# A change to a kernel

A Trainium2 kernel in Tile. Each change is traced through the code before it is run; then its result is given, and at the end why.

## The kernel

This version passes the check below. Parts that the changes do not touch are left out, as marked.

~~~python
import math
from contextlib import ExitStack
import concourse.bass as bass
import concourse.tile as tile
from concourse import mybir
from concourse.bass import ts
from concourse.masks import make_identity
from concourse._compat import with_exitstack
FP = mybir.dt.float32
I32 = mybir.dt.int32
AF = mybir.ActivationFunctionType
ALU = mybir.AluOpType
AX = mybir.AxisListType
PSUM = bass.MemoryType.PSUM
P = 128
EPS = 1e-5
L2_EPS = 1e-12
HEADS = 16
SCALE = 16.0
# ... lines 20 to 37 left out
):
    nc = tc.nc
    B, N, D = x.shape
    DC = D // P
    T = B * N
    NT = T // P
    TPB = N // P
    HID = wq.shape[1]
    DH = HID // HEADS
    QB = 512
    QT = QB // P
    NBLK = T // QB
    NJ = N // P
    PAIR = 2
    E = router.shape[1]
    I2 = w1.shape[2]
    I = I2 // 2
    FC = E * I // P
    IR = I - P
    TOP = 2
    SETS = ((0, (NBLK - 1) * QT), ((NBLK - 1) * QT, NT))
    FULL = -((E * (P - 1) - TOP * SETS[0][1] * P) // P)
    ONES = TOP * SETS[0][1] + E
    ALL = (TOP * NT * P + E * (P - 1)) // P
    PARTS = 3
    xt = x.rearrange("b (t p) d -> p (b t) d", p=P)
    ot = out.rearrange("b (t p) d -> p (b t) d", p=P)
    const = ctx.enter_context(tc.tile_pool(name="const", bufs=1))
    keep = ctx.enter_context(tc.tile_pool(name="keep", bufs=1))
    xs = keep.tile([P, NT, D], FP, name="xs")
    WEIGHT, TO, BATCH, ROW = D, D + 1, D + 2, D + 4
    rows = keep.tile([P, NT, ROW], FP, name="rows")
    hT = rows[:, :, :D].rearrange("p t (c q) -> p t c q", q=P)
# ... lines 71 to 73 left out
    place_i = keep.tile([P, NT, TOP], I32, name="place_i")
    second_to = keep.tile([P, NT], I32, name="second_to")
    at_w1 = keep.tile([P, ALL], I32, name="at_w1")
    at_w2 = keep.tile([P, ALL], I32, name="at_w2")
    wkv_sb = const.tile([P, DC, 2 * DH], FP, name="wkv_sb")
    wq_sb = const.tile([P, DC, HID], FP, tag="wq", name="wq_sb")
    wout_sb = const.tile([P, HEADS, D], FP, name="wout_sb")
    rt_sb = const.tile([P, DC, E], FP, name="rt_sb")
    cT_sb = const.tile([P, DC, B], FP, name="cT_sb")
    gn_col = const.tile([P, DC], FP, name="gn_col")
    wmod_sb = keep.tile([P, DC, 6 * D], FP, tag="w1", name="wmod_sb")
# ... lines 85 to 94 stand in the diff
    nc.sync.dma_start(out=wq_sb[:, :, :QB], in_=wq_in[:, :, :QB])
    for t in range(QT, TPB):
        nc.sync.dma_start(out=xs[:, t, :], in_=xt[:, t, :])
    nc.sync.dma_start(out=wq_sb[:, :, QB:], in_=wq_in[:, :, QB:])
    nc.sync.dma_start(out=wmod_sb[:, :, 2 * D :], in_=wmod_in[:, :, 2 * D :])
    nc.sync.dma_start(out=xs[:, TPB:, :], in_=xt[:, TPB:, :])
    nc.sync.dma_start(out=wout_sb, in_=wout.rearrange("(h p) n -> p h n", p=P))
    nc.sync.dma_start(out=rt_sb, in_=router.rearrange("(c p) e -> p c e", p=P))
    ident = const.tile([P, P], FP, name="ident")
    make_identity(nc, ident)
    ones = const.tile([P, P], FP, name="ones")
    nc.vector.memset(ones, 1.0)
    before = const.tile([P, P], FP, name="before")
    nc.gpsimd.affine_select(
# ... lines 109 to 119 stand in the diff
    gb = const.tile([P, B, D], FP, name="gb")
    one_cb = const.tile([P, D], FP, name="one_cb")
    sb = const.tile([P, D], FP, name="sb")
    latest = {}
    def rsqrt(out, src, scale, add):
        nc.gpsimd.tensor_scalar(out, src, scale, add, ALU.mult, ALU.add)
        latest["pool"] = nc.gpsimd.tensor_tensor(
            out, out, minus_half[:, : out.shape[1]], ALU.pow
        ).ins
    def statistics(pool, rows, n, name):
        mv = pool.tile([P, QT, 2], FP, tag="mv", name=f"mv_{name}")[:, :n, :]
        for i, row in enumerate(rows):
            st = pool.tile([P, 6], FP, tag="st", name=f"st_{name}_{i}")
            nc.vector.bn_stats(st, row)
            nc.vector.bn_aggr(mv[:, i, :], st)
        rs = pool.tile([P, QT], FP, tag="rs", name=f"rs_{name}")[:, :n]
        rsqrt(rs, mv[:, :, 1], 1.0, EPS)
        return mv, rs
# ... lines 138 to 140 left out
    class Scattered:
        def __init__(self, name):
            self.name, self.all = name, []
        def alone(self, ins, reason, keep=()):
            tc.declare_no_dep(ins, group=self.name, keep=keep, reason=reason)
            tc.add_to_no_dep_group(self.name, ins)
        def add(self, ins):
            self.alone(ins.ins, "each writes rows of its own")
            self.all.append(ins.ins)
        def read(self, ins, n):
            assert n <= len(self.all)
            self.alone(ins.ins, "the others write other rows", self.all[:n])
            for s in self.all[:n]:
                tc.add_manual_dep(
                    ins.ins,
                    s.name,
                    mybir.DependencyInfo(mybir.DependencyClass.Sync, mybir.DependencyReason.DATA),
                    reason="reads what they wrote",
# ... lines 159 to 165 stand in the diff
        work = attn.enter_context(tc.tile_pool(name="work", bufs=2))
        small = attn.enter_context(tc.tile_pool(name="small", bufs=4))
        ps_s = attn.enter_context(tc.tile_pool(name="ps_s", bufs=3, space=PSUM))
        ps_o = attn.enter_context(tc.tile_pool(name="ps_o", bufs=2, space=PSUM))
        ps_m = attn.enter_context(tc.tile_pool(name="ps_m", bufs=3, space=PSUM))
        gout_bc = work.tile([P, QT, D], FP, tag="proj", name="gout_bc", bufs=1)[:, 0, :]
        nc.sync.dma_start(out=gout_bc, in_=g_out.partition_broadcast(P))
        sc = small.tile([P, DC, B], FP, tag="sc", name="sc", bufs=1)
# ... lines 174 to 176 left out
        def mod_row(b, lo, n, name):
            ps = ps_m.tile([P, 2 * D], FP, tag="mm", name=f"{name}_{b}")
# ... lines 179 to 187 left out
        def modulate_in(b):
            ps = mod_row(b, 0, 2 * D, "s_c")
            nc.vector.tensor_scalar(one_ca[:, b, :], ps[:, D:], 1.0, None, ALU.add)
            nc.scalar.copy(sa[:, b, :], ps[:, :D])
        def gate(dst, b, lo, name):
            ps = mod_row(b, lo, D, name)
# ... lines 194 to 200 left out
        def gate_a(b):
            gate(gg[:, b, :], b, 2 * D, "ga")
            nc.vector.tensor_tensor(gg[:, b, :], gg[:, b, :], gout_bc, ALU.mult)
        def gate_b(b):
            gate(gb[:, b, :], b, 5 * D, "gb")
        def modulate_moe(b):
            ps = mod_row(b, 3 * D, 2 * D, "s_b")
            nc.vector.tensor_scalar(one_cb, ps[:, D:], 1.0, None, ALU.add)
            nc.scalar.copy(sb, ps[:, :D])
        def tables():
# ... lines 211 to 216 stand in the diff
                nc.vector.tensor_copy(rows[:, :, TO].bitcast(I32), second_to)
                nc.vector.tensor_scalar(second_to, second_to, 1, None, ALU.add)
                for b in range(B):
                    nc.vector.memset(rows[:, b * TPB : (b + 1) * TPB, BATCH:], float(b))
# ... lines 221 to 236 left out
        def load_w2():
            w2s = const.tile([P, E, 2, D], FP, tag="wq", name="w2s")
            w2_in = w2.rearrange("(e i) n -> i e n", i=I)
            nc.gpsimd.memset(w2s[:, :, 1, :], 0.0)
            nc.sync.dma_start(out=w2s[:, :, 0, :], in_=w2_in[:P])
            nc.sync.dma_start(out=w2s[:IR, :, 1, :], in_=w2_in[P:])
            w1_at.append(w2s)
# ... lines 244 to 258 stand in the diff
            b = t // TPB
            nc.vector.scalar_tensor_tensor(
                h, xs[:, t, :], mv[:, i, 0:1], one_ca[:, b, :], ALU.subtract, ALU.mult
            )
            nc.vector.scalar_tensor_tensor(
                h, h, rs[:, i : i + 1], sa[:, b, :], ALU.mult, ALU.add
            )
        def norm_again(t, h, mv, rs, i):
            z = work.tile([P, D], FP, tag="z", name=f"z_{t}")
            nc.vector.tensor_scalar(
# ... lines 269 to 283 stand in the diff
                    kv.rearrange("p a d -> p (a d)"),
                    hT[:, t, c, :],
                    wkv_sb[:, c, :],
# ... lines 287 to 300 stand in the diff
                kn_of[tiles[i]] = kn
        def prep_norm(t):
            mv, rs = statistics(small, [xs[:, t, :]], 1, f"p{t}")
            h = work.tile([P, D], FP, tag="h", name=f"h_{t}")
            norm_in(t, h, mv, rs, 0)
# ... lines 306 to 312 stand in the diff
            nc.scalar.copy(kT[:, ts(t, P)], kp)
        HG = QB // DH
        NG = HEADS // HG
        CW = P // HG
        class Queries:
# ... lines 318 to 324 stand in the diff
                q = pool.tile([P, HG, DH], FP, tag=tag, name=f"q_{self.blk}_{i}_{g}")
                for c in range(DC):
                    nc.tensor.matmul(
                        q.rearrange("p h d -> p (h d)"),
                        hT[:, self.blk * QT + i, c, :],
                        wq_sb[:, c, ts(g, QB)],
                        start=(c == 0),
                        stop=(c == DC - 1),
                    )
                self.made.append((g, i, normalised(q, HG, SCALE, f"q{self.blk}_{i}_{g}")))
            def turn(self, only_act=False):
                g, i, qn = self.made.pop(0)
                tp = ps_m.tile([P, HG, P], FP, tag="mm", name=f"qp_{self.blk}_{i}_{g}")
# ... lines 338 to 351 stand in the diff
            b = blk * QB // N
            sums, outs, probs = {}, {}, {}
# ... lines 354 to 362 stand in the diff
            def gather(h, j):
                p = probs.pop((h, j))
                if j == 0:
                    outs[h] = ps_o.tile([P, QB], FP, tag="o", name=f"o_{blk}_{h}")
                    sums[h] = work.tile(
# ... lines 368 to 376 stand in the diff
                if j == NJ - 1:
                    nc.scalar.copy(q.head(h), outs.pop(h))
            def close(h0):
                den = ps_m.tile([P, QB], FP, tag="mm", name=f"den_{blk}_{h0}")
                for i in range(HG):
# ... lines 382 to 427 left out
            ps = [ps_m.tile([P, D], FP, tag="mm", name=f"pr_{blk}_{i}") for i in range(2)]
# ... lines 429 to 437 left out
                ps = ps_m.tile([P, D], FP, tag="mm", name=f"pr_{blk}_{i}")
# ... lines 439 to 443 left out
        class Settle:
# ... lines 445 to 476 left out
            def turn(self, i):
                t = self.blk * QT + i
                row = rows[:, t, :D]
                mean, rs = self.of_x[i]
                nc.vector.scalar_tensor_tensor(
                    row, xs[:, t, :], mean, one_cb, ALU.subtract, ALU.mult
                )
                nc.vector.scalar_tensor_tensor(row, row, rs, sb, ALU.mult, ALU.add)
                tp = self.psum.tile([P, DC, P], FP, tag=self.tag, name=f"tp2_{t}")
                for c in range(DC):
                    nc.tensor.transpose(tp[:, c, :], row[:, ts(c, P)], ident)
                self.rT[i] = self.wide.tile([P, DC, P], FP, tag="h", name=f"rT_{t}")
                nc.scalar.copy(self.rT[i], tp)
            def logits(self, i):
                rT = self.rT[i]
                lg = self.psum.tile([P, E], FP, tag=self.tag, name=f"lg_{self.blk}_{i}")
                for c in range(DC):
                    nc.tensor.matmul(
                        lg, rT[:, c, :], rt_sb[:, c, :], start=(c == 0), stop=(c == DC - 1)
                    )
                nc.vector.tensor_copy(self.ls[:, i, :], lg)
            def weights(self):
                blk, ls = self.blk, self.ls
                t0 = blk * QT
                def wide(a):
                    return a.unsqueeze(2).to_broadcast([P, QT, E])
                def largest(k):
                    m = self.small.tile([P, QT], FP, tag="m", name=f"m_{blk}_{k}")
                    at = chosen[:, t0 : t0 + QT, k, :]
                    nc.vector.tensor_reduce(m, ls, AX.X, ALU.max)
                    nc.vector.tensor_tensor(at, ls, wide(m), ALU.is_equal)
                    nc.vector.tensor_tensor(
                        at, at, rank.unsqueeze(1).to_broadcast([P, QT, E]), ALU.mult
                    )
                    r = self.small.tile([P, QT], FP, tag="r", name=f"r_{blk}_{k}")
                    nc.vector.tensor_reduce(r, at, AX.X, ALU.max)
                    nc.vector.tensor_tensor(at, at, wide(r), ALU.is_equal)
                    return m, at
# ... lines 515 to 520 stand in the diff
                nc.vector.tensor_scalar(p1, e2, 1.0, None, ALU.add)
                nc.vector.reciprocal(p1, p1)
                nc.vector.tensor_tensor(e2, e2, p1, ALU.mult)
        filled = keep.tile([P, E], FP, name="filled")
        nc.vector.memset(filled, 0.0)
        full = keep.tile([P, E], FP, name="full")
        end = keep.tile([P, PARTS, E], FP, name="end")
        limit = keep.tile([P, E], FP, name="limit")
        below = keep.tile([P, E], FP, name="below")
        above = keep.tile([P, E], FP, name="above")
        def count(blk, work, psum, tag):
            t0 = blk * QT
            n = QT * TOP
            pairs = chosen[:, t0 : t0 + QT].rearrange("p t k e -> p (t k) e")
            ps = psum.tile([P, 2, n, E], FP, tag=tag, name=f"count_{blk}")
            for i, m in enumerate((before, ones)):
                nc.tensor.matmul(
                    ps[:, i].rearrange("p n e -> p (n e)"),
                    m,
                    pairs.rearrange("p n e -> p (n e)"),
# ... lines 541 to 570 stand in the diff
            pairs = chosen[:, t0:t1].rearrange("p t k e -> p (t k) e")
            number = place[:, t0:t1].rearrange("p t k -> p (t k)")
            def of_expert(table, name):
                each = work.tile([P, n, E], FP, tag="h", name=f"each_{name}_{i}")
                nc.vector.tensor_tensor(
                    each, pairs, table.unsqueeze(1).to_broadcast([P, n, E]), ALU.mult
                )
                out = work.tile([P, n], FP, tag="z", name=f"{name}_{i}")
                nc.vector.tensor_reduce(out, each, AX.X, ALU.add)
# ... lines 580 to 592 stand in the diff
            nc.vector.tensor_tensor(
                past,
                counts[:, m0:m1].unsqueeze(2).to_broadcast([P, n, k]),
                end[:, :parts].rearrange("p a e -> p (a e)").unsqueeze(1).to_broadcast([P, n, k]),
                ALU.is_ge,
            )
            owner = work.tile([P, n], FP, tag="z", name=f"owner_{m0}")
            nc.vector.tensor_reduce(owner, past, AX.X, ALU.add)
            nc.vector.tensor_scalar(owner, owner, float(k - 1), None, ALU.min)
            part = work.tile([P, n], FP, tag="h", name=f"part_{m0}")
            for a in range(1, parts):
                nc.vector.tensor_scalar(
                    part, owner, float(E), -float(E), ALU.is_ge, ALU.mult
                )
# ... lines 607 to 617 stand in the diff
            nc.vector.tensor_tensor(
                end[:, 1], end[:, 1], end[:, 0, E - 1 : E].to_broadcast([P, E]), ALU.add
            )
            nc.vector.tensor_scalar(limit, full, float(P), None, ALU.mult)
            nc.vector.tensor_tensor(below, end[:, 0], full, ALU.subtract)
# ... lines 623 to 649 stand in the diff
                out_offset=bass.IndirectOffsetOnAxis(ap=to, axis=0),
                in_=rows[:, t, :],
                in_offset=None,
            )
            into_x.add(ins)
        def scatter_some(k, t, n):
            to = work.tile([P, HG, DH], I32, tag="sq", name=f"to_{k}_{t}", bufs=1)[:, 0, :n]
# ... lines 657 to 662 left out
        def warm(n, name):
            ps = ps_m.tile([P, QB], FP, tag="mm", name=f"warm_{name}")
            for _ in range(n):
                nc.tensor.matmul(
                    ps.rearrange("p (a b) -> p a b", b=P),
                    ones,
                    ones.unsqueeze(1).to_broadcast([P, QB // P, P]),
                    start=True,
# ... lines 671 to 708 stand in the diff
                besides[h * NJ + j].append(lambda: f(*a))
            after = Queries(blk + 1) if blk + 1 < NBLK else None
# ... lines 711 to 729 stand in the diff
                at(4, 4, tables)
                at(5, 3, modulate_moe, 0)
                at(5, 6, modulate_in, 1)
            if blk == 1:
                at(9, 0, clear_sorted)
            if blk == N // QB:
                at(QT + 3, 2, modulate_moe, 1)
# ... lines 737 to 751 left out
            last = attention(blk, q, steps, besides)
            settle = Settle(blk)
# ... lines 754 to 763 left out
            if after is not None:
                settle.all_norms(0, QT)
            q = after
        w1_sb, w2s = w1_at
    with ExitStack() as moe:
        NEXT = 5
        me = moe.enter_context(tc.tile_pool(name="me", bufs=1))
        mg = moe.enter_context(tc.tile_pool(name="mg", bufs=3))
# ... lines 772 to 778 stand in the diff
        TURNS = 3
        acts = [mg.tile([P, 2 * P], FP, name=f"sact_{i}", bufs=1) for i in range(TURNS)]
        for a in acts:
            nc.gpsimd.memset(a[:, I:], 0.0)
        w1_flat = w1_sb.rearrange("p e c i -> p (e c i)")
        w2_flat = w2s.rearrange("p e c d -> p (e c d)")
        last = (E - 1) * DC * I2
# ... lines 786 to 788 left out
        class Sorted:
# ... lines 790 to 798 left out
            def turn(self):
                m = self.m
                tp = ps_t.tile([P, DC, P], FP, tag="t", name=f"xp_{m}")
                for c in range(DC):
                    nc.tensor.transpose(tp[:, c, :], self.x[:, ts(c, P)], ident)
                self.xT = mg.tile([P, DC, P], FP, tag="xT", name=f"xT_{m}")
                nc.scalar.copy(self.xT, tp)
# ... lines 806 to 827 left out
            def turn_back(self):
                m = self.m
                tp = ps_t.tile([P, 2, P], FP, tag="t", name=f"ap_{m}")
                for c in range(2):
                    nc.tensor.transpose(tp[:, c, :], self.act[:, ts(c, P)], ident)
                self.actT = mg.tile([P, 2, P], FP, tag="sactT", name=f"sactT_{m}")
                nc.scalar.copy(self.actT, tp)
            def down(self):
# ... lines 836 to 856 left out
                ins = nc.gpsimd.indirect_dma_start(
# ... lines 858 to 866 left out
            def gates(self):
                if self.m >= ONES:
                    self.gate = gb[:, B - 1, :]
                    return
                self.gate = mg.tile([P, D], FP, tag="gate", name=f"gate_{self.m}")
                nc.vector.scalar_tensor_tensor(
                    self.gate, gb_more, self.x[:, BATCH : BATCH + 1], gb[:, 0, :],
                    ALU.mult, ALU.add,
                )
        def fetch(t):
            y = row_buffer(f"y_{t}").rearrange("p (k d) -> p k d", k=TOP)
            load = nc.sync.dma_start(
                out=y,
                in_=results[TOP * t * P : TOP * (t + 1) * P, :].rearrange(
                    "(p k) d -> p k d", k=TOP
                ),
# ... lines 883 to 909 stand in the diff
            for f in late.get(m, ()):
                f()
            if m < ALL:
# ... lines 913 to 943 stand in the diff
    import concourse.bacc as bacc
    from concourse.bass_utils import run_bass_kernel_spmd
    w2 = np.asarray(inputs["L0_ffn_w2"])
# ... lines 947 to 979 left out
~~~

## The check

Each version is built for the chip and then run in the instruction-level simulator with its race detector on. The run must end, and the outputs must be finite and agree with the reference within bounds. A version can fail by a data race, a semaphore race, a deadlock, NaN or inf, wrong values, a read of memory that it has not written, or a refusal by the build. The simulator fills memory that was never written with NaN and refuses most reads of bytes that still belong to an earlier tile. Tile gives a tile its slot at its first write; tiles of one tag take their slots in the order in which the code first writes them, while other ready work may be reordered; a deadlock over slots is found when the kernel is built.

## Change 1, to the kernel above

~~~diff
--- before.py
+++ after.py
@@ -85,10 +85,8 @@
     wmod_in = wmod.rearrange("(c p) n -> p c n", p=P)
     wq_in = wq.rearrange("(c p) n -> p c n", p=P)
     nc.sync.dma_start(out=cT_sb, in_=cT.rearrange("(c p) b -> p c b", p=P))
-    for t in range(PAIR):
-        nc.sync.dma_start(out=xs[:, t, :], in_=xt[:, t, :])
     nc.sync.dma_start(out=wmod_sb[:, :, : 2 * D], in_=wmod_in[:, :, : 2 * D])
-    for t in range(PAIR, QT):
+    for t in range(QT):
         nc.sync.dma_start(out=xs[:, t, :], in_=xt[:, t, :])
     nc.sync.dma_start(out=gn_col, in_=g_norm.rearrange("(c p) -> p c", p=P))
     nc.sync.dma_start(out=wkv_sb, in_=wkv.rearrange("(c p) n -> p c n", p=P))
@@ -109,11 +107,17 @@
         before, ones, [[1, P]], ALU.is_gt, 0.0, base=0, channel_multiplier=-1
     )
     counts = const.tile([P, ALL], FP, name="counts")
+    in_rows = const.tile([P, NT], FP, name="in_rows")
     minus_half = const.tile([P, QT], FP, name="minus_half")
     nc.vector.memset(minus_half, -0.5)
     euler = const.tile([P, QT], FP, name="euler")
     nc.vector.memset(euler, math.e)
     rank = const.tile([P, E], FP, name="rank")
+    upto = const.tile([P, E, E], FP, name="upto")
+    nc.gpsimd.affine_select(
+        upto, ones[:, : E * E].rearrange("p (e f) -> p e f", f=E), [[1, E], [-1, E]], ALU.is_ge, 0.0,
+        base=0, channel_multiplier=0,
+    )
     one_ca = const.tile([P, B, D], FP, name="one_ca")
     sa = const.tile([P, B, D], FP, name="sa")
     gg = const.tile([P, B, D], FP, name="gg")
@@ -159,7 +163,7 @@
                 )
     into_x = Scattered("into_x")
     into_results = Scattered("into_results")
-    EARLY = 3
+    EARLY = 2
     mx = ctx.enter_context(tc.tile_pool(name="mx", bufs=1))
     with ExitStack() as attn:
         big = attn.enter_context(tc.tile_pool(name="big", bufs=1))
@@ -211,6 +215,7 @@
             with tc.issue_after(latest["pool"]), tc.issue_after(latest["vector"]):
                 nc.gpsimd.iota(at_w1, [[1, ALL]], base=0, channel_multiplier=0)
                 nc.vector.tensor_copy(counts, at_w1)
+                nc.vector.tensor_scalar(in_rows, counts[:, :NT], float(P), None, ALU.mult)
                 for e in range(E):
                     nc.vector.memset(rank[:, e : e + 1], float(E - e))
                 nc.gpsimd.iota(second_to, [[TOP * P, NT]], base=0, channel_multiplier=TOP)
@@ -244,15 +249,19 @@
         kT = big.tile([P, T], FP, name="kT")
         vs = big.tile([P, NT, DH], FP, name="vs")
         def normalised(src, n, scale, name):
+            return scaled(src, n, lengths(src, n, scale, name), name)
+        def lengths(src, n, scale, name):
             sq = work.tile([P, n, DH], FP, tag="sq", name=f"sq_{name}", bufs=1)
             rn = small.tile([P, n], FP, tag="rn", name=f"rn_{name}")
             nc.scalar.activation(sq, src, AF.Square)
             nc.vector.tensor_reduce(rn, sq, AX.X, ALU.add)
             rsqrt(rn, rn, 1.0 / ROOT_SCALE**2, L2_EPS / (scale * ROOT_SCALE) ** 2)
+            return rn
+        def scaled(src, n, rn, name):
             vn = work.tile([P, n, DH], FP, tag=f"vn{n}", name=f"vn_{name}")
-            nc.vector.tensor_tensor(
+            latest["multiplied"] = nc.vector.tensor_tensor(
                 vn, src, rn.unsqueeze(2).to_broadcast([P, n, DH]), ALU.mult
-            )
+            ).ins
             return vn
         z_of, kn_of = {}, {}
         def norm_in(t, h, mv, rs, i):
@@ -269,15 +278,21 @@
                 z, h, mv[:, i, 0:1], rs[:, i : i + 1], ALU.subtract, ALU.mult
             )
             z_of[t] = z
-        def key_value(t, pool, tag):
+        def transposed(t, both):
             z = z_of.pop(t)
             tp = ps_m.tile([P, DC, P], FP, tag="mm", name=f"tp_{t}")
             for c in range(DC):
                 nc.tensor.transpose(tp[:, c, :], z[:, ts(c, P)], ident)
             for c in range(DC):
-                nc.scalar.activation(
-                    hT[:, t, c, :], tp[:, c, :], AF.Copy, scale=gn_col[:, c : c + 1]
-                )
+                if both and c:
+                    nc.vector.tensor_scalar(
+                        hT[:, t, c, :], tp[:, c, :], gn_col[:, c : c + 1], None, ALU.mult
+                    )
+                else:
+                    nc.scalar.activation(
+                        hT[:, t, c, :], tp[:, c, :], AF.Copy, scale=gn_col[:, c : c + 1]
+                    )
+        def key_value(t, pool, tag):
             kv = pool.tile([P, 2, DH], FP, tag=tag, name=f"kv_{t}")
             for c in range(DC):
                 nc.tensor.matmul(
@@ -287,14 +302,17 @@
                     start=(c == 0),
                     stop=(c == DC - 1),
                 )
+            return kv
+        def value(t, kv):
             nc.scalar.copy(vs[:, t, :], kv[:, 1, :])
-            return kv
-        def normalised_keys(tiles, kvs):
+        def key_lengths(tiles, kvs):
             rn = small.tile([P, QT], FP, tag="rn", name=f"rnk_{tiles[0]}")[:, : len(tiles)]
             for i, kv in enumerate(kvs):
                 sq = work.tile([P, HG, DH], FP, tag="sq", name=f"sqk_{tiles[i]}", bufs=1)
                 nc.scalar.activation(sq[:, 0, :], kv[:, 0, :], AF.Square, accum_out=rn[:, i : i + 1])
             rsqrt(rn, rn, 1.0 / ROOT_SCALE**2, L2_EPS / ROOT_SCALE**2)
+            return rn
+        def normalised_keys(tiles, kvs, rn):
             for i, kv in enumerate(kvs):
                 kn = work.tile([P, DH], FP, tag="vn1", name=f"vnk_{tiles[i]}")
                 nc.vector.tensor_scalar(kn, kv[:, 0, :], rn[:, i : i + 1], None, ALU.mult)
@@ -306,7 +324,10 @@
             mv, rs = statistics(small, [h], 1, f"n{t}")
             norm_again(t, h, mv, rs, 0)
         def prep_kv(t):
-            normalised_keys([t], [key_value(t, ps_m, "mm")])
+            transposed(t, False)
+            kv = key_value(t, ps_m, "mm")
+            value(t, kv)
+            normalised_keys([t], [kv], key_lengths([t], [kv]))
         def prep_key(t):
             kp = ps_m.tile([P, P], FP, tag="mm", name=f"kp_{t}")
             nc.tensor.transpose(kp, kn_of.pop(t), ident)
@@ -318,7 +339,7 @@
             def __init__(self, blk):
                 self.blk = blk
                 self.groups = []
-                self.units = [(g, i) for g in range(NG) for i in range(QT)]
+                self.units = [(g, i) for g in range(not blk, NG) for i in range(QT)]
                 self.made = []
             def make(self, pool=ps_m, tag="mm"):
                 g, i = self.units.pop(0)
@@ -338,14 +359,16 @@
                 for j in range(HG):
                     nc.tensor.transpose(tp[:, j, :], qn[:, j, :], ident)
                 if i == 0:
-                    self.groups.append(
-                        big.tile([P, HG, QB], FP, tag="qT", name=f"qT_{self.blk}_{g}", bufs=NG + 1)
-                    )
+                    self.group(g)
                 dst = self.groups[g][:, :, ts(i, P)]
                 if i % 2 and not only_act:
                     nc.vector.tensor_copy(dst, tp)
                 else:
                     nc.scalar.copy(dst, tp)
+            def group(self, g):
+                self.groups.append(
+                    big.tile([P, HG, QB], FP, tag="qT", name=f"qT_{self.blk}_{g}", bufs=NG + 1)
+                )
             def head(self, h):
                 return self.groups[h // HG][:, h % HG, :]
         def attention(blk, q, steps, besides):
@@ -354,9 +377,9 @@
             left = {h: NJ for h in range(HEADS)}
             def score(h, j):
                 s = ps_s.tile([P, QB], FP, tag="s", name=f"s_{blk}_{h}_{j}")
-                nc.tensor.matmul(
+                latest["tensor"] = nc.tensor.matmul(
                     s, kT[:, ts(b * NJ + j, P)], q.head(h), start=True, stop=True
-                )
+                ).ins
                 p = work.tile([P, QB], FP, tag="p", name=f"p_{blk}_{h}_{j}", bufs=4)
                 nc.scalar.activation(p, s, AF.Exp)
                 probs[h, j] = p
@@ -368,9 +391,9 @@
                         [P, QB], FP, tag="sum", name=f"sum_{blk}_{h}", bufs=HG + 1
                     )
                     probs[h] = p
-                nc.tensor.matmul(
+                latest["tensor"] = nc.tensor.matmul(
                     outs[h], vs[:, b * NJ + j, :], p, start=(j == 0), stop=(j == NJ - 1)
-                )
+                ).ins
                 if j:
                     first = probs.pop(h) if j == 1 else sums[h]
                     latest["vector"] = nc.vector.tensor_tensor(sums[h], first, p, ALU.add).ins
@@ -515,6 +538,9 @@
                 m1, at1 = largest(0)
                 nc.vector.scalar_tensor_tensor(ls, at1, FAR, ls, ALU.mult, ALU.add)
                 m2, at2 = largest(1)
+                self.largest = m1, m2
+            def shares(self):
+                t0, (m1, m2) = self.blk * QT, self.largest
                 p1, e2 = rows[:, t0 : t0 + QT, WEIGHT], share[:, t0 : t0 + QT]
                 nc.vector.tensor_tensor(e2, m2, m1, ALU.subtract)
                 nc.gpsimd.tensor_tensor(e2, euler, e2, ALU.pow)
@@ -541,30 +567,37 @@
                     start=True,
                     stop=True,
                 )
+            sums = [
+                work.tile([P, n + 1, E], FP, tag="runs", name=f"runs_{blk}_{i}") for i in range(2)
+            ]
+            nc.vector.tensor_copy(sums[0][:, 0], filled)
+            nc.vector.tensor_copy(sums[0][:, 1:], ps[:, 1])
+            by = 1
+            while by <= n:
+                old, new = sums
+                nc.vector.tensor_tensor(new[:, by:], old[:, by:], old[:, : n + 1 - by], ALU.add)
+                nc.vector.tensor_copy(new[:, :by], old[:, :by])
+                sums, by = [new, old], 2 * by
             own = work.tile([P, n, E], FP, tag="z", name=f"own_{blk}")
-            for i in range(n):
-                nc.vector.tensor_tensor(own[:, i], ps[:, 0, i], filled, ALU.add)
-                nc.vector.tensor_tensor(filled, filled, ps[:, 1, i], ALU.add)
+            nc.vector.tensor_tensor(own, ps[:, 0], sums[0][:, :n], ALU.add)
+            nc.vector.tensor_copy(filled, sums[0][:, n])
             nc.vector.tensor_tensor(own, own, pairs, ALU.mult)
             nc.vector.tensor_reduce(
                 place[:, t0 : t0 + QT].rearrange("p t k -> p (t k)"), own, AX.X, ALU.add
             )
         def tiles_of(out, work, op, first, n):
             over = work.tile([P, E, n], FP, tag="z", name=f"over_{first}")
-            nc.vector.tensor_scalar(
-                over, counts[:, first : first + n].unsqueeze(1).to_broadcast([P, E, n]),
-                float(P), None, ALU.mult,
-            )
             nc.vector.tensor_tensor(
-                over, filled.unsqueeze(2).to_broadcast([P, E, n]), over, op
+                over,
+                filled.unsqueeze(2).to_broadcast([P, E, n]),
+                in_rows[:, first : first + n].unsqueeze(1).to_broadcast([P, E, n]),
+                op,
             )
             nc.vector.tensor_reduce(out, over, AX.X, ALU.add)
-        def summed(end, n):
-            nc.vector.tensor_copy(end[:, 0:1], n[:, 0:1])
-            for e in range(1, E):
-                nc.vector.tensor_tensor(
-                    end[:, e : e + 1], end[:, e - 1 : e], n[:, e : e + 1], ALU.add
-                )
+        def summed(end, n, work, name):
+            part = work.tile([P, E, E], FP, tag="z", name=f"part_{name}")
+            nc.vector.tensor_tensor(part, upto, n.unsqueeze(1).to_broadcast([P, E, E]), ALU.mult)
+            nc.vector.tensor_reduce(end, part, AX.X, ALU.add)
         def places(i, work):
             t0, t1 = SETS[i]
             n = (t1 - t0) * TOP
@@ -580,13 +613,13 @@
                 return out
             beyond = of_expert(limit, "limit")
             nc.vector.tensor_tensor(beyond, number, beyond, ALU.is_ge)
+            first = of_expert(below, "below")
+            nc.vector.tensor_tensor(first, first, number, ALU.add)
             more = of_expert(above, "above")
             nc.vector.tensor_tensor(beyond, beyond, more, ALU.mult)
-            nc.vector.tensor_tensor(number, number, beyond, ALU.add)
-            first = of_expert(below, "below")
-            nc.vector.tensor_tensor(
-                place_i[:, t0:t1].rearrange("p t k -> p (t k)"), number, first, ALU.add
-            )
+            return nc.vector.tensor_tensor(
+                place_i[:, t0:t1].rearrange("p t k -> p (t k)"), first, beyond, ALU.add
+            ).ins
         def experts(m0, m1, parts, work, tag):
             n, k = m1 - m0, parts * E
             past = work.tile([P, n, k], FP, tag=tag, name=f"past_{m0}")
@@ -607,11 +640,9 @@
                 nc.vector.tensor_tensor(owner, owner, part, ALU.add)
             nc.vector.tensor_scalar(at_w1[:, m0:m1], owner, float(DC * I2), None, ALU.mult)
             nc.vector.tensor_scalar(at_w2[:, m0:m1], owner, float(2 * D), None, ALU.mult)
-        def in_rows(table):
-            nc.vector.tensor_scalar(table, table, float(P), None, ALU.mult)
         def place_first(work):
             tiles_of(full, work, ALU.is_ge, 1, SETS[0][1])
-            summed(end[:, 0], full)
+            summed(end[:, 0], full, work, "full")
             nc.vector.tensor_scalar(
                 end[:, 1], rank, -1.0, float(E + 1), ALU.mult, ALU.add
             )
@@ -623,27 +654,30 @@
             nc.vector.tensor_scalar(above, end[:, 1], -1.0, None, ALU.add)
             nc.vector.tensor_tensor(above, above, end[:, 0], ALU.subtract)
             for table in (below, above):
-                in_rows(table)
+                nc.vector.tensor_scalar(table, table, float(P), None, ALU.mult)
             places(0, work)
             experts(0, FULL, 1, work, "h")
+        def limits_of_second():
+            nc.vector.tensor_scalar(full, full, 1.0, None, ALU.add)
+            nc.vector.tensor_scalar(limit, full, float(P), None, ALU.mult)
+            nc.vector.tensor_tensor(below, end[:, 1], full, ALU.subtract)
+            nc.vector.tensor_scalar(below, below, float(P), None, ALU.mult)
         def place_second(work):
             more = end[:, 2]
-            tiles_of(limit, work, ALU.is_gt, 0, NT)
-            nc.vector.tensor_scalar(full, full, 1.0, None, ALU.add)
-            nc.vector.tensor_tensor(limit, limit, full, ALU.subtract)
-            nc.vector.tensor_scalar(limit, limit, 0.0, None, ALU.max)
-            summed(more, limit)
+            needs = work.tile([P, E], FP, tag="needs", name="needs")
+            tiles_of(needs, work, ALU.is_gt, 0, NT)
+            nc.vector.tensor_tensor(needs, needs, full, ALU.subtract)
+            nc.vector.tensor_scalar(needs, needs, 0.0, None, ALU.max)
+            summed(more, needs, work, "more")
             nc.vector.tensor_tensor(
                 more, more, end[:, 1, E - 1 : E].to_broadcast([P, E]), ALU.add
             )
-            nc.vector.tensor_tensor(below, end[:, 1], full, ALU.subtract)
-            nc.vector.tensor_tensor(above, more, limit, ALU.subtract)
+            nc.vector.tensor_tensor(above, more, needs, ALU.subtract)
             nc.vector.tensor_tensor(above, above, end[:, 1], ALU.subtract)
-            nc.vector.tensor_scalar(limit, full, float(P), None, ALU.mult)
-            for table in (below, above):
-                in_rows(table)
-            places(1, work)
-            experts(FULL, ALL, PARTS, work, "past")
+            nc.vector.tensor_scalar(above, above, float(P), None, ALU.mult)
+            placed = places(1, work)
+            with tc.issue_after(placed):
+                experts(FULL, ALL, PARTS, work, "past")
         def scatter(to, t):
             ins = nc.gpsimd.indirect_dma_start(
                 out=sorted_x,
@@ -671,38 +705,131 @@
                     stop=True,
                 )
         q = Queries(0)
-        pairs = [list(range(t, t + PAIR)) for t in range(0, QT, PAIR)]
-        first = [statistics(small, [xs[:, t, :] for t in ts2], PAIR, f"p{ts2[0]}") for ts2 in pairs]
-        warm(3, "a")
-        modulate_in(0)
-        warm(5, "b")
-        second, hs = [], {}
-        for ts2, (mv, rs) in zip(pairs, first):
-            both = work.tile([P, QB], FP, tag="p", name=f"h_{ts2[0]}", bufs=4)
-            for i, t in enumerate(ts2):
-                hs[t] = both[:, ts(i, D)]
-                norm_in(t, hs[t], mv, rs, i)
-            second.append(statistics(small, [hs[t] for t in ts2], PAIR, f"n{ts2[0]}"))
-        for n, (ts2, (mv, rs)) in enumerate(zip(pairs, second)):
-            for i, t in enumerate(ts2):
-                norm_again(t, hs[t], mv, rs, i)
-            normalised_keys(ts2, [key_value(t, ps_o, "o") for t in ts2])
-            for t in ts2:
-                q.make(ps_s, "s")
-            if n:
-                for t in ts2:
-                    q.turn(True)
-            for t in ts2:
+        q.group(0)
+        def some_queries(tiles, h0):
+            u = ps_s.tile([P, PAIR, PAIR, DH], FP, tag="s", name=f"q_{tiles[0]}_{h0}")
+            for i, t in enumerate(tiles):
+                for c in range(DC):
+                    nc.tensor.matmul(
+                        u[:, i].rearrange("p h d -> p (h d)"),
+                        hT[:, t, c, :],
+                        wq_sb[:, c, h0 * DH : (h0 + PAIR) * DH],
+                        start=(c == 0),
+                        stop=(c == DC - 1),
+                    )
+            return u.rearrange("p i h d -> p (i h) d")
+        def turn_some(tiles, h0, vn):
+            tp = ps_m.tile([P, PAIR, PAIR, P], FP, tag="mm", name=f"qp_{tiles[0]}_{h0}")
+            for h in range(PAIR):
+                for i in range(PAIR):
+                    nc.tensor.transpose(tp[:, h, i, :], vn[:, i * PAIR + h, :], ident)
+            dst = q.groups[0][:, h0 : h0 + PAIR, tiles[0] * P : (tiles[0] + PAIR) * P]
+            nc.scalar.copy(dst.rearrange("p h (i k) -> p h i k", k=P), tp)
+        low, high = [list(range(t, t + PAIR)) for t in range(0, QT, PAIR)]
+        def first_norm(tiles, mv, rs):
+            both = work.tile([P, QB], FP, tag="p", name=f"h_{tiles[0]}", bufs=4)
+            hs = [both[:, ts(i, D)] for i in range(PAIR)]
+            for i, t in enumerate(tiles):
+                norm_in(t, hs[i], mv, rs, i)
+            return hs
+        def second_norm(tiles, hs, mv, rs):
+            for i, t in enumerate(tiles):
+                norm_again(t, hs[i], mv, rs, i)
+        middle, last = [list(range(t, t + PAIR)) for t in range(QT, TPB, PAIR)]
+        engines = {
+            mybir.EngineType.PE,
+            mybir.EngineType.DVE,
+            mybir.EngineType.Activation,
+            mybir.EngineType.Pool,
+        }
+        with tc.manual_schedule(engines=engines):
+            warm(3, "a")
+            x_low = statistics(small, [xs[:, t, :] for t in low], PAIR, "p_low")
+            x_high = statistics(small, [xs[:, t, :] for t in high], PAIR, "p_high")
+            modulate_in(0)
+            none = small.tile([P, 1], FP, name="none", bufs=1)
+            nc.scalar.activation(none, ones[:, 0:1], AF.Exp)
+            warm(7, "b")
+            h_low = first_norm(low, *x_low)
+            n_low = statistics(small, h_low, PAIR, "n_low")
+            h_high = first_norm(high, *x_high)
+            second_norm(low, h_low, *n_low)
+            n_high = statistics(small, h_high, PAIR, "n_high")
+            for t in low:
+                transposed(t, True)
+            kv_low = [key_value(t, ps_o, "o") for t in low]
+            for t, kv in zip(low, kv_low):
+                value(t, kv)
+            rk_low = key_lengths(low, kv_low)
+            second_norm(high, h_high, *n_high)
+            x_mid = statistics(small, [xs[:, t, :] for t in middle], PAIR, "p_mid")
+            for t in high:
+                transposed(t, True)
+            q_low = some_queries(low, 0)
+            normalised_keys(low, kv_low, rk_low)
+            rq_low = lengths(q_low, HG, SCALE, "q_low")
+            kv_high = [key_value(t, ps_o, "o") for t in high]
+            for t in low:
                 prep_key(t)
-        for t in ts2:
-            q.turn(True)
-        HALF = NJ // 2
+            for t, kv in zip(high, kv_high):
+                value(t, kv)
+            rk_high = key_lengths(high, kv_high)
+            q_high = some_queries(high, 0)
+            both = work.tile([P, QB], FP, tag="p", name="h_mid", bufs=4)
+            h_mid = [both[:, ts(i, D)] for i in range(PAIR)]
+            norm_in(middle[0], h_mid[0], *x_mid, 0)
+            vn_low = scaled(q_low, HG, rq_low, "q_low")
+            rq_high = lengths(q_high, HG, SCALE, "q_high")
+            norm_in(middle[1], h_mid[1], *x_mid, 1)
+            turn_some(low, 0, vn_low)
+            q_more = some_queries(low, PAIR)
+            n_mid = statistics(small, h_mid, PAIR, "n_mid")
+            warm(1, "c")
+            vn_high = scaled(q_high, HG, rq_high, "q_high")
+            anchor = latest["multiplied"]
+            turn_some(high, 0, vn_high)
+            normalised_keys(high, kv_high, rk_high)
+            for t in high:
+                prep_key(t)
+            second_norm(middle, h_mid, *n_mid)
+        made = {}
+        def norms_of_last():
+            with tc.issue_after(anchor):
+                x_last = statistics(small, [xs[:, t, :] for t in last], PAIR, "p_last")
+                h_last = []
+                for i, t in enumerate(last):
+                    h = work.tile([P, D], FP, tag="h", name=f"h_{t}")
+                    norm_in(t, h, *x_last, i)
+                    h_last.append(h)
+                n_last = statistics(small, h_last, PAIR, "n_last")
+                second_norm(last, h_last, *n_last)
+        def on_tensor(f, *a):
+            with tc.issue_after(latest["tensor"]):
+                f(*a)
+        def turn_rows(tiles):
+            for t in tiles:
+                transposed(t, False)
+        def keys_of(tiles):
+            kvs = [key_value(t, ps_m, "mm") for t in tiles]
+            for t, kv in zip(tiles, kvs):
+                value(t, kv)
+            normalised_keys(tiles, kvs, key_lengths(tiles, kvs))
+        def turn_keys(tiles):
+            for t in tiles:
+                prep_key(t)
+        def finish_low():
+            turn_some(low, PAIR, normalised(q_more, HG, SCALE, "q_more"))
+        def make_rest():
+            made["rest"] = normalised(some_queries(high, PAIR), HG, SCALE, "q_rest")
+        def turn_rest():
+            turn_some(high, PAIR, made["rest"])
+        FIRST = ((0, NJ // 2), (NJ // 2, NJ // 2 + PAIR), (NJ // 2 + PAIR, NJ))
         settle = None
         for blk in range(NBLK):
             steps = [(h, j) for h in range(HEADS) for j in range(NJ)]
             if blk == 0:
                 steps[: 2 * NJ] = [
-                    (h, j + k) for k in (0, HALF) for h in range(2) for j in range(HALF)
+                    (h, j) for j0, j1 in FIRST for h in range(2) for j in range(j0, j1)
                 ]
             besides = {n: [] for n in range(len(steps))}
             def at(h, j, f, *a):
@@ -711,19 +838,27 @@
             for h in range(HEADS):
                 src = q if h < HEADS - HG else after
                 if src is not None:
-                    at(h, 0, src.make)
-                    at(h, 4, src.turn)
+                    late = (11, 8, 5, 1)[h] if not blk and h < HG else 0
+                    at(h, late, src.make)
+                    at(h, late + 4, src.turn)
             if settle is not None:
                 for i in range(QT):
                     at(1 + i, 2, settle.turn, i)
                     at(1 + i, 3, settle.logits, i)
                 at(1 + QT, 2, settle.weights)
+                at(1 + QT, 2, settle.shares)
                 at(1 + QT, 4, count, blk - 1, work, ps_m, "mm")
             if blk == 0:
-                for i, t in enumerate(range(QT, TPB)):
-                    at(0, i, prep_norm, t)
-                    at(0, i + 1, prep_kv, t)
-                    at(0, i + 2, prep_key, t)
+                at(0, 0, norms_of_last)
+                at(0, 0, on_tensor, turn_rows, middle)
+                at(0, 1, on_tensor, keys_of, middle)
+                at(0, 3, finish_low)
+                at(0, 5, on_tensor, turn_keys, middle)
+                at(0, 5, on_tensor, turn_rows, last)
+                at(0, 6, on_tensor, keys_of, last)
+                at(1, 2, on_tensor, turn_keys, last)
+                at(1, 1, make_rest)
+                at(1, 5, turn_rest)
                 for b in range(B):
                     at(2 + b, 3, gate_a, b)
                     at(2 + b, 6, gate_b, b)
@@ -772,7 +907,6 @@
         ms = moe.enter_context(tc.tile_pool(name="ms", bufs=2))
         RING = 18
         mr = moe.enter_context(tc.tile_pool(name="mr", bufs=RING))
-        my = moe.enter_context(tc.tile_pool(name="my", bufs=4))
         ps_u = moe.enter_context(tc.tile_pool(name="ps_u", bufs=3, space=PSUM))
         ps_t = moe.enter_context(tc.tile_pool(name="ps_t", bufs=3, space=PSUM))
         ps_y = moe.enter_context(tc.tile_pool(name="ps_y", bufs=2, space=PSUM))
@@ -883,27 +1017,30 @@
             )
             into_results.read(load, ONES if t < SETS[0][1] else ALL)
             return y
-        def combine(t, y):
-            res = my.tile([P, D], FP, tag="res", name=f"res_{t}")
-            nc.vector.tensor_tensor(res, y[:, 0, :], y[:, 1, :], ALU.add)
-            nc.vector.tensor_tensor(res, res, xs[:, t, :], ALU.add)
-            nc.sync.dma_start(out=ot[:, t, :], in_=res)
+        def combine(t, y, queue):
+            sum_ = y[:, 0, :]
+            nc.vector.tensor_tensor(sum_, sum_, y[:, 1, :], ALU.add)
+            nc.vector.tensor_tensor(sum_, sum_, xs[:, t, :], ALU.add)
+            queue.dma_start(out=ot[:, t, :], in_=sum_)
         settle.pools(mg, ms, ps_t, "t")
         gb_more = mg.tile([P, D], FP, name="gb_more", bufs=1)
         nc.vector.tensor_tensor(gb_more, gb[:, 1, :], gb[:, 0, :], ALU.subtract)
         tiles = []
         fetched, have = [], 0
-        LAG = 4
+        back = done = 0
         late = {
             0: [lambda: settle.all_norms(QT - 1, QT)],
             1: [lambda: settle.turn(QT - 2)],
             2: [lambda: settle.logits(QT - 2)],
-            5: [lambda: settle.turn(QT - 1)],
-            6: [lambda: settle.logits(QT - 1), settle.weights],
-            8: [lambda: count(NBLK - 1, mg, ps_t, "t"), lambda: place_second(mg)],
+            3: [limits_of_second],
+            4: [lambda: settle.turn(QT - 1)],
+            5: [lambda: settle.logits(QT - 1), settle.weights],
+            6: [settle.shares],
+            7: [lambda: count(NBLK - 1, mg, ps_t, "t"), lambda: place_second(mg)],
         }
-        SCATTERS = 9
-        for m in range(ALL + LAG):
+        SCATTERS = 8
+        LATER = 24
+        for m in range(ALL + 3):
             there = ALL if m >= SCATTERS + TOP else FULL
             while len(tiles) < min(m + 1 + PRE, there):
                 tiles.append(Sorted(len(tiles)))
@@ -913,31 +1050,31 @@
                 tiles[m].turn()
             if 0 <= m - 1 < ALL:
                 tiles[m - 1].up()
-            if 0 <= m - 3 < ALL:
-                tiles[m - 3].gates()
-                tiles[m - 3].turn_back()
-            if m >= LAG:
-                tiles[m - LAG].down()
+            sooner = m >= LATER
+            while back < min(m - 2 + sooner, ALL):
+                tiles[back].gates()
+                tiles[back].turn_back()
+                back += 1
+            while done < min(m - 3 + sooner, ALL):
+                tiles[done].down()
+                done += 1
             if SCATTERS <= m < SCATTERS + TOP:
                 k = m - SCATTERS
-                with tc.issue_after(tiles[m - LAG].scattered):
+                with tc.issue_after(tiles[done - 1].scattered):
                     if k:
                         choose_second(*SETS[1])
                     for t in range(*SETS[1]):
                         scatter(place_i[:, t, k : k + 1], t)
-            n = (m - (ONES + LAG - 1)) * 2
-            for t in range(have, max(have, min(n, SETS[0][1]))):
-                fetched.append((m, t, fetch(t)))
+            for t in range(have, min(max(have, 2 * (done - ONES)), SETS[0][1])):
+                fetched.append((t, fetch(t)))
                 have = t + 1
-            while fetched and fetched[0][0] <= m - 2:
-                with tc.issue_after(tiles[m - LAG].evicted.ins):
-                    combine(*fetched.pop(0)[1:])
-        assert have == SETS[0][1]
-        for _, t, y in fetched:
-            combine(t, y)
-        fetched = [(t, fetch(t)) for t in range(*SETS[1])]
-        for t, y in fetched:
-            combine(t, y)
+        assert have == SETS[0][1] and done == ALL
+        for i, (t, y) in enumerate(fetched):
+            behind = tiles[min(ALL - 3 + i // 2, ALL - 1)].evicted.ins
+            with tc.issue_after(behind):
+                combine(t, y, nc.sync if i < PAIR * 2 else nc.scalar)
+        for t, y in [(t, fetch(t)) for t in range(*SETS[1])]:
+            combine(t, y, nc.sync)
 _OUT = ((2, 1024, 256), "float32")
 def kernel(**inputs):
     import numpy as np
~~~

### Trace

1. Hunks in order.
- Loads of `xs` tiles 0 to 3 move behind the first `wmod` load.
- New const tiles `in_rows`, `upto`; `EARLY` becomes 2; `tables` fills `in_rows`.
- `normalised` splits into `lengths` and `scaled`; `key_value` splits into `transposed`, `key_value`, `value`; `normalised_keys` gets its lengths from `key_lengths`.
- `Queries` skips group 0 for block 0; `group` is split out; `latest["tensor"]` is recorded.
- `weights` splits off `shares`; `count` becomes a doubling scan with tag "runs"; `tiles_of` and `summed` are rewritten.
- `places` is reordered, using tags "z" and "h"; `place_first`, `limits_of_second` and `place_second` change.
- The prologue becomes a `manual_schedule` on four engines, with tags "s", "o", "mm", "p", "z", "rs", "mv", "rn", "vn1", "vn4" and "sq".
- Block 0 gets new `besides`; the expert loop gets `back`/`done` counters; `combine` works in place and pool `my` goes.

2. Shapes. `_OUT` gives B=2, N=1024, D=256, so DC=2, NT=16, TPB=8, QT=4, NBLK=4, NJ=8. `kp` is [P, P] and is the transpose of a [P, DH] tile, so DH=128, HG=4, NG=4. SETS is ((0,12),(12,16)).

3. `upto`: does the select give a lower triangle? Pattern `[[1, E], [-1, E]]` with `is_ge` keeps 1 where e - f >= 0. `summed` multiplies by n[f] and reduces over f, so end[e] is the sum of n[0..e], as the old chain gave. `ones` is memset before it. E*E must fit the 128 columns of `ones`; the router shape is not printed, and E=8 gives 64.

4. `in_rows`: formerly a function, now a tile. Both printed callers were replaced by explicit multiplies by P. `place_first` reads columns 1 to 12 and `place_second` 0 to 15, all written by `in_rows, counts[:, :NT]` in `tables`.

5. Scan in `count`: n=8, nine entries, entry 0 = `filled`, the others `ps[:, 1]`. Passes run at by=1, 2, 4, 8, with `new[:, by:]` and the copied `new[:, :by]` covering all nine. After by=8, entry 8 includes entry 0, so `filled` is right and `sums[0][:, :n]` is the exclusive prefix. Only one operand of `own` comes from PSUM, as the Trainium skill's PSUM page requires for VectorE. The two "runs" tiles fit two slots.

6. Prologue, tag "o" (2 slots): `kv_low` takes both. `kv_high` waits on `normalised_keys(low, ...)`, which comes earlier in the DVE order than anything needing `kv_high`. That read needs `rk_low`, whose Pool work follows only statistics already produced. No cycle arises.

7. Prologue, tag "z" (2 slots): z_0 and z_1 are read by the transposes of `transposed(t, True)` for low, coded before `second_norm(high, ...)`. z_4 and z_5 follow the transposes of high. z_6 waits on the transposes of middle, which need only score 0 ahead of them, or a score or two more; the DVE edge to `anchor` does not hold them. It closes without a loop.

8. Tags "mv" and "rs" (4 slots): x_low, x_high, n_low, n_high, then x_mid reuses x_low's slot after `first_norm(low, ...)`. "rn" has four before the loop. "sq" with one slot: ACT's next Square waits on a DVE reduce that is earlier in DVE order. "s" has three: q_low, q_high, q_more; the first two are released by `scaled`, leaving room for scores.

9. Query layout: `u` is 2*2*128 fp32 = 2 KiB, one bank. Its two groups run one after the other, so the second `start` clears bits only of a finished group. Index `i * PAIR + h` matches `(i h)`, and the copy into `dst` has matching dims. Units for block 0: groups 1 to 3 times 4 = 12, against 12 heads with `h < HEADS - HG`.

10. Block 0 timing: makes fall at steps 11, 16, 21, 25 and turns at 15, 20, 25, 29; head 4 starts at 32. Keys 6 and 7 are turned at step 10 and first scored at 12. How far `score` runs ahead is in left-out lines. `last` is rebound by `last = attention(...)`, but only after block 0's callbacks ran.

11. `places`, tag "z". `of_expert` takes `out = work.tile([P, n], FP, tag="z", ...)` on each call. Old order: `beyond`, then `more`, multiply, add into `number`, then `first`. At `first`'s first write, `more` has had its last read, so two tiles live at once was the peak.

12. New order: `beyond = of_expert(limit, ...)` takes z slot A and is compared in place. `first = of_expert(below, ...)` takes slot B and gets `number` added. Then `more = of_expert(above, ...)` needs a third slot. `beyond` is still read by `beyond, beyond, more`, and `first` by the final add into `place_i`. Neither can be released before `more` exists, so three are live at once.

13. How many slots are there? `place_second(mg)` uses `mg`, opened with `bufs=3`; three slots suffice there. For `place_first` the call is in left-out lines. Its set is tiles 0 to 11, whose last count, of block 2, is issued in block 3's attention. The scatter helper `scatter_some` allocates its index from attention's `work`. That pool is `tc.tile_pool(name="work", bufs=2)`, and its "z" has no override in `of_expert` or in `norm_again`. Of the attention pools it is the one carrying tags "z" and "h" that `place_first` uses. With `bufs=2`, the reduce that first writes `more` waits for `beyond` or `first`, whose last readers themselves wait on `more`. Tile's slot allocation finds this cycle at build time.

14. Remaining places. `place_second` now keeps `limit` at full*P from `limits_of_second`, and `needs` carries the old temporary, so the algebra agrees. `combine` overwrites `y[:, 0, :]` after its load and stores from it; the row buffer is held until that DMA is done. `back` and `done` both reach ALL by m = ALL+2. `shares` after `weights` reads `self.largest` held in "m" tiles.

15. Weighing: the arithmetic holds and the prologue closes. The three live "z" tiles in `places(0, work)` against two slots do not depend on any schedule, given the attention `work` pool; the unseen call is the only doubt. A slot cycle at build precedes anything the simulator would meet. The forecast is a deadlock found when the kernel is built.

Verdict before the run: it deadlocks (chance of passing: 14 in 100).

### Result

The version deadlocked.

~~~text
DeadlockException: Deadlock detected!
Tile w2s_6014 (needed by I-6015, InstMemset from kernel.py::245) is waiting for a slot of tag 'wq' of pool 'const' (bufs=1); all of that tag's slots are held by wq_sb_71.
Tile above_0_5463 (needed by I-5464, InstTensorReduce from kernel.py::612) is waiting for a slot of tag 'z' of pool 'work' (bufs=2); all of that tag's slots are held by below_0_5458, limit_0_5453.
If the tiles on a line above must be live at the same time, raise bufs= for their tag or give some of them another tag.
  line 1113, in kernel: with tile.TileContext(nc) as tc:
~~~

## Trying a fix

Steps 12 and 13 found this: `above_0` waits for a slot of 'z' in 'work' (bufs=2), held by `below_0` and `limit_0`. The `w2s` wait on `wq_sb` likely follows from it. A repair must finish with `above` before `below` takes a slot; reordering costs no memory.

~~~diff
--- before.py
+++ after.py
@@ -614,8 +614,8 @@
             beyond = of_expert(limit, "limit")
             nc.vector.tensor_tensor(beyond, number, beyond, ALU.is_ge)
+            more = of_expert(above, "above")
+            nc.vector.tensor_tensor(beyond, beyond, more, ALU.mult)
             first = of_expert(below, "below")
             nc.vector.tensor_tensor(first, first, number, ALU.add)
-            more = of_expert(above, "above")
-            nc.vector.tensor_tensor(beyond, beyond, more, ALU.mult)
             return nc.vector.tensor_tensor(
                 place_i[:, t0:t1].rearrange("p t k -> p (t k)"), first, beyond, ALU.add
~~~

`more` ends at the multiply, so `first` can take its slot and only two 'z' tiles live together. The sum is unchanged, and no tile or byte is added. The wait on `wq_sb` should clear once the vector work moves on. The remaining risk is a fault in the expert loop hidden so far, such as row buffers held by the late combines against `RING = 18`; by the printed counts they fit closely. Chance of passing: 83 in 100.

The patched version passed the check.

The run confirms the reorder for the check; the patched version was not run on a chip. The patch cures the fault and gives up only the change's placing of `first` and its add ahead of `more`. "A repair must finish with `above`" is too strong: a third 'z' slot or a separate tag for `beyond` would also break the cycle, at the cost of space. The try's row-buffer count and its reading of the `w2s` line rest partly on left-out lines.

## Why change 1 failed

The check's text and the message point to the rule: a tag has `bufs` slots, and a slot is freed only after its tile's last use, so a first write must not wait for a slot that only its own successors free. Before the change, the multiply consumed `more` before `first` was made, which kept `places` at two 'z' tiles. The message does not tie its `w2s` line to this cycle; the passing run, with that line's code untouched, supports reading it as a consequence.

On a chip. The build stops while the instructions are being ordered, so no program exists and nothing reaches a chip.

The trace in hindsight. The trace's forecast was right, and by the real cause: step 12 decided it.

Step 13 inferred the pool from `scatter_some`, because the call of `place_first` is left out; the message settles that doubt. E=8 in step 3 is a guess that neither message nor result states. Step 7's "need only score 0 ahead" rests on the left-out attention loop; the passing run shows that the patched version has no deadlock there, not that this count is exact.

Step 1 is false at "Loads of `xs` tiles 0 to 3 move behind": only tiles 0 and 1 move, since the old `range(PAIR, QT)` loop already stood after that `wmod` load. Nothing hangs on it.

To carry over. When a change reorders calls of a helper that takes a tile of one fixed tag per call, count at each new first write the tiles of that tag whose last readers wait on the new tile, and see that they are fewer than the tag's `bufs`: that of the pool actually passed in, unless the tile's own `bufs` is an override.
